# A change to a kernel

A Trainium2 kernel in raw Bass. Each change is traced through the code before it is run; then its result is given, and at the end why.

## The inputs

From the reference program:

~~~python
kernel_name = 'mk_gnn_preln_d1_gnn_r8_c4ee98'
_drawn_inputs = setup_inputs
def setup_inputs(seed: int=0):
    np.random.seed(seed)
    _w = jnp.asarray
    def _rec_inputs():
        import jax
        import jax.numpy as jnp
        _gk = jax.random.key(seed)
        x = -0.000202 + 1 * jax.random.normal(jax.random.fold_in(_gk, 1), (6250, 128), jnp.float32)
        src = jax.random.randint(jax.random.fold_in(_gk, 2), (200000,), 0, 6250, jnp.int32)
        dst = jnp.minimum((6250 * jax.random.uniform(jax.random.fold_in(_gk, 3), (200000,)) ** 2.0).astype(jnp.int32), 49999)
        _o = jnp.argsort(dst, stable=True)
        src = src[_o]
        dst = dst[_o]
        edge_attr_4 = -0.000107899 + 1.00008 * jax.random.normal(jax.random.fold_in(_gk, 11), (200000, 4), jnp.float32)
        edge_attr_8 = jax.random.uniform(jax.random.fold_in(_gk, 12), (200000, 8), jnp.float32, 0.0, 1)
        return (x, src, dst, edge_attr_4, edge_attr_8)
    x, src, dst, edge_attr_4, edge_attr_8 = _rec_inputs()
    def _L0_gnn_setup():
        import jax, jax.numpy as jnp
        import numpy as np
        MUL = 32
        N_NODES = 6250
        N_EDGES = 100000
        R3 = np.sqrt(3.0).astype(np.float32)
        key = jax.random.key(seed)
        ks = jax.random.split(key, 12)
        inp = {}
        inp['node_feats'] = jax.random.normal(ks[0], (N_NODES, 4 * MUL), dtype=jnp.float32)
        inp['edge_attrs'] = jax.random.normal(ks[1], (N_EDGES, 4), dtype=jnp.float32)
        inp['edge_feats'] = jax.random.uniform(ks[2], (N_EDGES, 8), dtype=jnp.float32)
        inp['edge_index'] = jax.random.randint(ks[3], (2, N_EDGES), 0, N_NODES)
        inp['W_up_s'] = jax.random.normal(ks[4], (MUL, MUL), dtype=jnp.float32)
        inp['W_up_v'] = jax.random.normal(ks[5], (MUL, MUL), dtype=jnp.float32)
        inp['A1'] = jax.random.normal(ks[6], (8, 64), dtype=jnp.float32) / np.sqrt(8.0)
        inp['b1'] = jnp.zeros((64,), dtype=jnp.float32)
        inp['A2'] = jax.random.normal(ks[7], (64, 64), dtype=jnp.float32) / np.sqrt(64.0)
        inp['b2'] = jnp.zeros((64,), dtype=jnp.float32)
        inp['A3'] = jax.random.normal(ks[8], (64, 4 * MUL), dtype=jnp.float32) * (10.0 * np.sqrt(6.0 / (64 + 4 * MUL)))
        inp['W_out_s'] = jax.random.normal(ks[9], (2 * MUL, MUL), dtype=jnp.float32)
        inp['W_out_v'] = jax.random.normal(ks[10], (2 * MUL, MUL), dtype=jnp.float32)
        return inp
    _L0_gnn_all = _L0_gnn_setup()
    _L0_gnn_in = {k: v for k, v in _L0_gnn_all.items() if k in ('W_up_s', 'W_up_v', 'A1', 'b1', 'A2', 'b2', 'A3', 'W_out_s', 'W_out_v')}
    del _L0_gnn_all
    return {'x': x, 'src': src, 'dst': dst, 'edge_attr_4': edge_attr_4, 'edge_attr_8': edge_attr_8, 'L0_gnn_W_up_s': _L0_gnn_in['W_up_s'], 'L0_gnn_W_up_v': _L0_gnn_in['W_up_v'], 'L0_gnn_A1': _L0_gnn_in['A1'], 'L0_gnn_b1': _L0_gnn_in['b1'], 'L0_gnn_A2': _L0_gnn_in['A2'], 'L0_gnn_b2': _L0_gnn_in['b2'], 'L0_gnn_A3': _L0_gnn_in['A3'], 'L0_gnn_W_out_s': _L0_gnn_in['W_out_s'], 'L0_gnn_W_out_v': _L0_gnn_in['W_out_v']}
def setup_inputs(seed=0):
    import zlib
    import numpy as np
    out = dict(_drawn_inputs(seed))
    spreads = {'L0_gnn_b1': (0.0, 0.1), 'L0_gnn_b2': (0.0, 0.1)}
    factors = {}
    for name, (base, spread) in spreads.items():
        noise = np.random.default_rng([zlib.crc32(name.encode()), seed]).standard_normal(out[name].shape)
        drawn = base * np.exp(spread * noise) if base else spread * noise
        out[name] = jnp.asarray(drawn.astype(out[name].dtype))
    for name, factor in factors.items():
        out[name] = (out[name] * factor).astype(out[name].dtype)
    return out
~~~

## The kernel

This version passes the check below. Parts that the changes do not touch are left out, as marked.

~~~python
from contextlib import ExitStack
import numpy as np
import concourse.bass as bass
from concourse import mybir
F32, I32 = mybir.dt.float32, mybir.dt.int32
ALU, ACT, AX = mybir.AluOpType, mybir.ActivationFunctionType, mybir.AxisListType
P = 128
MUL = 32
F = 4 * MUL
HID = 64
EF = 8
N_NODES, N_EDGES = 6250, 200000
NT = -(-N_NODES // P)
NPAD = NT * P
CT = 7
NCH = NT // CT
PIECES = [(0, 4), (4, 3)]
GROUP = 2 * P
QT = 4
QUADS = 4
OW = QT
TILES = QT * QUADS
BLOCK = TILES * P
BODY = 4
QB = BODY * QUADS
NB = -(-N_EDGES // (BLOCK * 2)) * 2
NJ = -(-NB // BODY)
NBP = NJ * BODY
LAST_QUADS = (NB - (NJ - 1) * BODY) * QUADS
LAST_OCTS = LAST_QUADS // 2
LAST_BLOCKS = LAST_QUADS // QUADS
RING = 2 * QUADS
HBUF = 2
NW = NB * BLOCK // GROUP
HT = TILES // 2
EPAD = NBP * BLOCK
W = 32
GP = 112
XW = NPAD + W
MAX_ROUNDS = NPAD // W + 1
PICK_SLOT = QT * RING - 1
SINGLE_SLOT = PICK_SLOT + 1
SINGLE_PART = P // BODY
PICKS = QB // RING
PICK_STEPS = 6
PICK_LAG = RING - PICK_STEPS
PICK_BLOCKS = [NT * c // PICK_STEPS for c in range(PICK_STEPS + 1)]
SLOTS = 2
MSG_SLOTS = 4
HOT_SLOTS = 4
OCTS = QB // 2
CH = 2 * F
OUT_LAG = 2
EPS = 1e-5
MLP_HALF = HT * P // 2
EF_ROWS = 48
MLP_WEIGHT_LOADS = 4
OCT_EDGES = 2 * QT * P
LAST_EDGES = N_EDGES - (NJ - 1) * BODY * BLOCK
MSG_CREDIT = RING
SCATTER_CREDIT = MSG_SLOTS
W_CREDIT = RING
SUMS_CREDIT = 2
TURN_CREDIT = 2
OUT_CREDIT = 2
ADD_CREDIT = 2 * OW
SRC_CREDIT = 16
PICKED_CREDIT = 1
PAIR_CREDIT = 1
def quad_tiles(p):
    o, half = divmod(p, 2)
    begins = [o * OCT_EDGES + w * GROUP + half * P for w in range(OW)]
    return sum(b < LAST_EDGES for b in begins)
def quad_gathers(p):
    if p == QB - 1:
        return QT - 2
    return QT - 1 if p % RING == RING - 1 else QT
def quad_slot(p):
    return QT * (p % RING) + (1 if p == QB - 1 else 0)
def gnn_layer_kernel(nc, x, xT, src, dst, dst_groups, picks, singles, attr, efT, W_up, A1, A2, A3, biases, W_out, outT):
    table = nc.dram_tensor("node_table", (NPAD, F), F32, kind="Internal").ap()
    starts_dram = nc.dram_tensor("window_starts", (1, NW), F32, kind="Internal").ap()
    spans_dram = nc.dram_tensor("window_spans", (1, NW), F32, kind="Internal").ap()
    ctx = ExitStack()
    with ctx:
        def sb(name, shape, dt=F32):
            return ctx.enter_context(nc.sbuf_tensor(name, shape, dt))
        def pb(name, shape):
            return ctx.enter_context(nc.psum_tensor(name, shape, F32))
        def sem(name):
            return ctx.enter_context(nc.semaphore(name))
        xT_sb = sb("xT_sb", [P, XW])
        center = sb("center", [P, P])
        w_up = sb("w_up", [F, F])
# ... lines 95 to 98 left out
        w_out = sb("w_out", [P, 2, F])
        identity = sb("identity", [P, P])
# ... lines 101 to 119 left out
        scaled_eps = sb("scaled_eps", [P, 1])
        std = sb("std", [P, NT])
        rstd = sb("rstd", [P, NT])
        rows = sb("rows", [P, SINGLE_SLOT + 1, F])
        msgs = sb("msgs", [P, MSG_SLOTS, QT, 2, F])
        onehot = sb("onehot", [P, HOT_SLOTS, HT, 4, W])
        rel = sb("rel", [P, HT])
        sums = sb("sums", [P, 2, CH + F])
# ... lines 128 to 136 left out
        src_in = sb("src_in", [P, BODY, TILES], I32)
        x_sb = sb("x_sb", [P, NT, F])
        tab_sb = sb("tab_sb", [P, NT, F])
        pick = x_sb
        relu_c = msgs[:].rearrange("p a b c d -> p (a b c d)")[:, 0:2 * CT * P].rearrange("p (b n) -> p b n", b=2)
        dst_g = h2[:].rearrange("p a b c -> p (a b c)")[0:GP, 0:NW // GP * GROUP].bitcast(I32).rearrange("p (g e) -> p g e", e=GROUP)
        ps_mlp = pb("ps_mlp", [P, 2, MLP_HALF])
        psw = pb("psw", [P, 2, 512])
        edge_w = psw[:].rearrange("p a b -> p (a b)")[:, QT * F // 2:QT * F // 2 + QT * F]
# ... lines 146 to 154 left out
        src_first = sem("src_first")
# ... lines 156 to 160 left out
        out_loaded = sem("out_loaded")
        center_built = sem("center_built")
        identity_built = sem("identity_built")
# ... lines 164 to 176 left out
        rounds_step = sem("rounds_step")
        edge_zeroed = sem("edge_zeroed")
        out_scaled = sem("out_scaled")
        round_step = sem("round_step")
        ef_loaded = [sem(f"ef_loaded{b}") for b in range(BODY)]
        attr_loaded = [sem(f"attr_loaded{b}") for b in range(BODY)]
        src_loaded = [sem(f"src_loaded{b}") for b in range(BODY)]
        gathered = [sem(f"gathered{p}") for p in range(QB)]
# ... lines 185 to 213 left out
        with nc.Block() as block:
            @block.sync
            def _(sp):
                for b in range(BODY):
                    sp.dma_start(src_in[:, b, :], src[b, :, :]).then_inc(src_first, 16)
                for c in range(NCH):
                    cols = slice(c * CT * P, (c + 1) * CT * P)
                    sp.dma_start(xT_sb[:, cols], xT[:, cols]).then_inc(xT_loaded[c], 16)
                    sp.dma_start(x_sb[:, c * CT:(c + 1) * CT, :],
                                 x[cols, :].rearrange("(t p) f -> p t f", p=P)).then_inc(x_loaded[c], 16)
                    if c == 1:
                        sp.dma_start(dst_g, dst_groups).then_inc(dst_loaded, 16)
                for c in range(NCH):
                    for k, (t0, nt) in enumerate(PIECES):
                        t = c * CT + t0
                        sp.wait_ge(table_piece[k], c + 1)
                        sp.dma_start(table[t * P:(t + nt) * P, :].rearrange("(t p) f -> p t f", p=P),
                                     tab_sb[:, t:t + nt, :]).then_inc(table_stored, 16)
                    if c == 1:
                        sp.wait_ge(groups_reduced, 3)
                        sp.dma_start(starts_dram.rearrange("a (p g) -> (a p) g", p=GP),
                                     group_stats[:, 0, :]).then_inc(groups_stored, 16)
                        sp.dma_start(spans_dram.rearrange("a (p g) -> (a p) g", p=GP),
                                     group_span[:, :]).then_inc(groups_stored, 16)
                sp.wait_ge(src_first, 16 * BODY)
            @block.gpsimd
            def _(pool):
                def variance(c):
                    pool.wait_ge(bn_done, c + 1)
                    n = slice(c * CT, (c + 1) * CT)
                    pool.tensor_tensor(mean_gap[:, n], bn[:, n, 1], bn[:, n, 4], ALU.subtract).then_inc(stats_step, 1)
                    pool.tensor_tensor(m2_sum[:, n], bn[:, n, 2], bn[:, n, 5], ALU.add).then_inc(stats_step, 1)
                    pool.wait_ge(stats_step, 5 * c + 1)
                    pool.tensor_tensor(gap_sq[:, n], mean_gap[:, n], mean_gap[:, n], ALU.mult).then_inc(stats_step, 1)
                    pool.wait_ge(stats_step, 5 * c + 3)
                    pool.tensor_scalar(gap_sq[:, n], gap_sq[:, n], F / 4.0, None, ALU.mult).then_inc(stats_step, 1)
                    pool.wait_ge(stats_step, 5 * c + 4)
                    pool.tensor_tensor(var_sum[:, n], gap_sq[:, n], m2_sum[:, n], ALU.add).then_inc(stats_step, 1)
                pool.memset(center[:, :], -1.0 / P).then_inc(center_built, 1)
                pool.wait_ge(center_built, 1)
                pool.affine_select(out=center[:, :], in_=center[:, :], compare_op=ALU.not_equal, fill=1.0 - 1.0 / P,
                                   base=0, pattern=[[-1, P]], channel_multiplier=1).then_inc(center_built, 1)
                pool.memset(identity[:, :], 0.0).then_inc(identity_built, 1)
                pool.wait_ge(identity_built, 1)
                pool.affine_select(out=identity[:, :], in_=identity[:, :], compare_op=ALU.not_equal, fill=1.0,
                                   base=0, pattern=[[-1, P]], channel_multiplier=1).then_inc(identity_built, 1)
                pool.iota(iota_i[:, :], pattern=[[1, W]], base=0, channel_multiplier=0).then_inc(iota_built, 1)
                pool.iota(node_i[:, :], pattern=[[P, NT]], base=0, channel_multiplier=1).then_inc(iota_built, 1)
                pool.memset(offset[:, :], 0.0).then_inc(iota_built, 1)
                pool.memset(scaled_eps[:, :], MUL * EPS).then_inc(iota_built, 1)
                pool.memset(xT_sb[:, NPAD:XW], 0.0).then_inc(edge_zeroed, 1)
                for c in range(NCH):
                    variance(c)
                pool.wait_ge(groups_stored, 32)
                pool.dma_start(span_row[:, :], spans_dram).then_inc(groups_back, 16)
                pool.dma_start(start_row[:, :], starts_dram).then_inc(groups_back, 16)
                pool.dma_start(start_all[:, :], starts_dram.broadcast_to([P, NW])).then_inc(groups_back, 16)
                pool.wait_ge(out_loaded, 16)
                pool.tensor_scalar(w_out[:, :, :], w_out[:, :, :], 0.1 * (2.0 * MUL) ** -0.5, None,
                                   ALU.mult).then_inc(out_scaled, 1)
                pool.wait_ge(out_scaled, 1)
                s3 = slice(3 * MUL, 4 * MUL)
                pool.tensor_scalar(w_out[s3, 1, 0:MUL], w_out[s3, 1, 0:MUL], 3.0 ** -0.5, None,
                                   ALU.mult).then_inc(out_scaled, 1)
                pool.wait_ge(out_scaled, 2)
                pool.wait_ge(identity_built, 2)
                pool.wait_ge(edge_zeroed, 1)
            @block.scalar
            def _(act):
                act.dma_start(w_up[:, :], W_up).then_inc(up_loaded, 16)
                act.dma_start(a1_bd[:, :], A1).then_inc(mlp_loaded, 16)
                act.dma_start(a2_bd[:, :], A2).then_inc(mlp_loaded, 16)
                act.dma_start(a3_bd[:, :], A3).then_inc(mlp_loaded, 16)
                act.dma_start(biases_sb[:, :], biases).then_inc(mlp_loaded, 16)
                act.dma_start(w_out[:, :, :], W_out).then_inc(out_loaded, 16)
                act.wait_ge(iota_built, 4)
                act.activation(warm[:, :], offset[:, :], ACT.Sqrt)
                def relu(c):
                    for k, (t0, nt) in enumerate(PIECES):
                        act.wait_ge(centered, 2 * c + k + 1)
                        if c >= 2:
                            act.wait_ge(up_done, 2 * (c - 2) + k + 1)
                        act.activation(relu_c[:, c % 2, t0 * P:(t0 + nt) * P], psc[:, k, 0:nt * P],
                                       ACT.Relu).then_inc(relu_done, 1)
                    n = slice(c * CT, (c + 1) * CT)
                    act.wait_ge(stats_step, 5 * (c + 1))
                    act.activation(std[:, n], var_sum[:, n], ACT.Sqrt, scale=MUL / F, bias=scaled_eps[:, 0:1]).then_inc(std_done, 1)
                def table_rows(c):
                    act.wait_ge(rstd_done, c + 1)
                    t0, nt = PIECES[0]
                    act.wait_ge(up_done, 2 * c + 1)
                    for t in range(c * CT + t0, c * CT + t0 + nt):
                        last = act.activation(tab_sb[:, t, :], psu[c % 2][:, 0, (t - c * CT) * P:(t - c * CT + 1) * P],
                                              ACT.Copy, scale=rstd[:, t:t + 1])
                    last.then_inc(table_piece[0], 1)
                relu(0)
                for c in range(NCH):
                    if c + 1 < NCH:
                        relu(c + 1)
                    table_rows(c)
            @block.vector
            def _(dve):
                def stats(c):
                    dve.wait_ge(x_loaded[c], 16)
                    for t in range(c * CT, (c + 1) * CT):
                        last = dve.bn_stats(bn[:, t, :], x_sb[:, t, :])
                    last.then_inc(bn_done, 1)
                def invert(c):
                    n = slice(c * CT, (c + 1) * CT)
                    dve.wait_ge(std_done, c + 1)
                    dve.reciprocal(rstd[:, n], std[:, n]).then_inc(rstd_done, 1)
                def table_rows(c):
                    t0, nt = PIECES[1]
                    n = slice(c * CT + t0, c * CT + t0 + nt)
                    dve.wait_ge(rstd_done, c + 1)
                    dve.wait_ge(up_done, 2 * c + 2)
                    dve.tensor_tensor(tab_sb[:, n, :], psu[c % 2][:, 1, 0:nt * P].rearrange("p (t f) -> p t f", f=F),
                                      rstd[:, n].unsqueeze(2).broadcast_to([P, nt, F]), ALU.mult).then_inc(table_piece[1], 1)
                def place_iota():
                    dve.wait_ge(iota_built, 4)
                    dve.wait_ge(up_done, 2 * NCH)
                    dve.tensor_copy(node_ps, node_i[:, :])
                    dve.tensor_copy(iota_ps, iota_i[:, :]).then_inc(rounds_step, 1)
                def count_rounds():
                    dve.wait_ge(groups_back, 48)
                    dve.tensor_reduce(span_max[:, :], span_row[:, :], AX.X, ALU.max).then_inc(rounds_step, 1)
                    dve.wait_ge(rounds_step, 2)
                    dve.tensor_copy(span_int[:, :], span_max[:, :]).then_inc(rounds_step, 1)
                    dve.wait_ge(rounds_step, 3)
                    dve.tensor_scalar(span_windows[:, :], span_int[:, :], W.bit_length() - 1, None,
                                      ALU.arith_shift_right).then_inc(rounds_step, 1)
                    dve.wait_ge(rounds_step, 4)
                    dve.tensor_scalar(rounds_sb[:, :], span_windows[:, :], 1.0, float(MAX_ROUNDS),
                                      ALU.add, ALU.min).then_inc(rounds_step, 1)
                    dve.wait_ge(rounds_step, 5)
                stats(0)
                stats(1)
                invert(0)
                dve.wait_ge(dst_loaded, 16)
                dve.tensor_reduce(group_stats[:, 0, :], dst_g, AX.X, ALU.min).then_inc(groups_reduced, 1)
                for c in range(NCH):
                    table_rows(c)
                    if c + 2 < NCH:
                        stats(c + 2)
                    if c + 1 < NCH:
                        invert(c + 1)
                    if c == 1:
                        dve.tensor_reduce(group_stats[:, 1, :], dst_g, AX.X, ALU.max).then_inc(groups_reduced, 1)
                        dve.wait_ge(groups_reduced, 2)
                        dve.tensor_tensor(group_span[:, :], group_stats[:, 1, :], group_stats[:, 0, :],
                                          ALU.subtract).then_inc(groups_reduced, 1)
                place_iota()
                count_rounds()
            @block.tensor
            def _(pe):
                pe.wait_ge(center_built, 2)
                def center_chunk(c):
                    pe.wait_ge(xT_loaded[c], 16)
                    for k, (t0, nt) in enumerate(PIECES):
                        if c >= 1:
                            pe.wait_ge(relu_done, 2 * (c - 1) + k + 1)
                        n0 = (c * CT + t0) * P
                        nc.tensor.matmul(psc[:, k, 0:nt * P], center[:, :], xT_sb[:, n0:n0 + nt * P],
                                         start=True, stop=True).then_inc(centered, 1)
                def up_chunk(c):
                    for k, (t0, nt) in enumerate(PIECES):
                        pe.wait_ge(relu_done, 2 * c + k + 1)
                        if c >= 2:
                            pe.wait_ge(table_piece[k], c - 1)
                        for t in range(nt):
                            last = nc.tensor.matmul(psu[c % 2][:, k, t * P:(t + 1) * P],
                                                    relu_c[:, c % 2, (t0 + t) * P:(t0 + t + 1) * P],
                                                    w_up[:, :], start=True, stop=True)
                        last.then_inc(up_done, 1)
                center_chunk(0)
                pe.wait_ge(up_loaded, 16)
                for c in range(NCH):
                    if c + 1 < NCH:
                        center_chunk(c + 1)
                    up_chunk(c)
                pe.wait_ge(mlp_loaded, 16 * MLP_WEIGHT_LOADS)
        rounds = nc.values_load(rounds_sb[0:1, 0:1], min_val=1, max_val=MAX_ROUNDS)
        with nc.Fori(0, rounds):
            with nc.Block() as block:
                @block.sync
                def _(sp):
# ... lines 400 to 411 left out
                    def claim_singles(j):
                        sp.wait_ge(list_loaded, j * 16 + 16)
                        sp.sem_inc(singles_claimed, 1)
                        sp.wait_ge(msgs_ready, j * QB + MSG_CREDIT)
                        sp.sem_inc(singles_claimed, 1)
                    def gather_singles(b):
# ... lines 418 to 421 left out
                        for e, node in enumerate(nodes, e0):
                            sp.dma_start(rows[e:e + 1, SINGLE_SLOT, :], table[bass.ds(node, 1), :]
                                         ).then_inc(singles_gathered[b], 16)
                    def load_block(j, b):
                        last_quad = b * QUADS + QUADS - 1
                        sp.wait_ge(gathered[last_quad], j * 16 * quad_gathers(last_quad) + 16 * quad_gathers(last_quad))
                        load_src(j + 1, b)
                        sp.wait_ge(l1_done, j * BODY + b + 1)
                        load_ef(j + 1, b)
                        sp.wait_ge(onehot_ready, j * OCTS + 2 * b + 2)
                        load_attr(j + 1, b)
# ... lines 433 to 435 left out
                    def load_picks(j, i):
                        sp.dma_start(picks_in[:, i, :], picks[bass.ds(j, 1), :].broadcast_to([P, P])).then_inc(picks_loaded, 16)
                    load_list(0)
                    load_picks(0, 0)
# ... lines 440 to 444 left out
                    sp.wait_ge(picks_loaded, 16)
                    load_picks(1, 1)
                    sp.wait_ge(table_stored, 16 * NCH * len(PIECES))
                    with sp.Fori(0, NJ - 1) as j:
                        claim_singles(j)
                        for b in range(BODY):
                            gather_singles(b)
                            if b == BODY - 1:
                                load_list(j + 1)
                            if b > 0:
                                load_block(j, b - 1)
                            if b % 2 == 1:
                                next_picks(j, b // 2)
                        load_block(j, BODY - 1)
                    sp.wait_ge(list_loaded, 16 * NJ)
                    sp.wait_ge(picks_loaded, 16 * NJ * PICKS)
                    for b in range(BODY):
                        sp.wait_ge(src_loaded[b], 16 * NJ)
                        sp.wait_ge(ef_loaded[b], 16 * NJ)
                        sp.wait_ge(attr_loaded[b], 32 * NJ)
                    for p in range(QB):
                        sp.wait_ge(gathered[p], (NJ - 1) * 16 * quad_gathers(p) + 16 * quad_tiles(p))
                    for b in range(BODY):
                        sp.dma_start(src_in[:, b, :], src[b, :, :]).then_inc(src_again, 16)
                    sp.wait_ge(src_again, 16 * BODY)
                @block.gpsimd
                def _(pool):
                    pool.wait_ge(table_stored, 16 * NCH * len(PIECES))
                    def gather(j, p, tiles=QT):
                        b, k = divmod(p, QUADS)
                        if k == 0:
                            pool.wait_ge(src_loaded[b], j * 16 + 16)
                        pool.wait_ge(msgs_ready, j * QB + p + 1)
                        pool.sem_inc(slots_claimed, 1)
                        for t in range(tiles):
                            at = QT * k + t
                            pool.indirect_dma_start(
                                out=rows[:, quad_slot(p) + t, :], out_offset=None, in_=table,
                                in_offset=bass.IndirectOffsetOnAxis(ap=src_in[:, b, at:at + 1], axis=0),
                            ).then_inc(gathered[p], 16)
                    with pool.Fori(0, NJ - 1) as j:
                        for p in range(QB):
                            gather(j, p, quad_gathers(p))
                    for p in range(LAST_QUADS):
                        gather(NJ - 1, p, quad_tiles(p))
                    for p in range(QB):
                        pool.wait_ge(gathered[p], (NJ - 1) * 16 * quad_gathers(p) + 16 * quad_tiles(p))
                    pool.dma_reset()
                @block.scalar
                def _(act):
                    act.sem_inc(h2_ready, PAIR_CREDIT)
                    act.sem_inc(sums_copied, SUMS_CREDIT)
                    act.sem_inc(turned_copied, TURN_CREDIT)
                    def silu_1(j, b):
                        act.wait_ge(l1_done, j * BODY + b + 1)
                        act.wait_ge(l2_done, j * BODY + b + PAIR_CREDIT)
                        act.activation(h1[:, :, :], ps_mlp[:, :, :], ACT.Silu, bias=biases_sb[:, 0:1]).then_inc(h1_ready, 1)
                    def silu_2(j, b):
                        act.wait_ge(l2_done, j * BODY + b + 1 + PAIR_CREDIT)
                        act.wait_ge(w_ready, j * QB + QUADS * b + QUADS)
                        act.activation(h2[:, b % HBUF, :, :], ps_mlp[:, :, :], ACT.Silu, bias=biases_sb[:, 1:2]).then_inc(h2_ready, 1)
                    def copy_sums(j, o, picks=True):
                        act.wait_ge(scatter_done, j * QB + 2 * o + 2 + SCATTER_CREDIT)
                        act.wait_ge(sums_turned, j * OCTS + o + 1)
                        k = o % (RING // 2)
                        cols = CH + F if picks and k < PICK_STEPS // 2 else CH
                        if cols > CH:
                            act.wait_ge(pick_used, (j * PICKS + o // (RING // 2)) * PICK_STEPS + 2 * k + 2)
                            act.wait_ge(picked, (j * PICKS + o // (RING // 2)) * 2 + (1 if k == 2 else 0) + PICKED_CREDIT)
                        act.activation(sums[:, o % 2, 0:cols], pss[:, o % 2, 0:cols], ACT.Copy).then_inc(sums_copied, 1)
                    def copy_turned(j, o):
                        act.wait_ge(sums_turned, j * OCTS + o + 1 + TURN_CREDIT)
                        act.wait_ge(out_ready, j * OCTS + o + 1)
                        act.activation(sums_t[:, o % 2], pst.rearrange("p (k n) -> p k n", k=2),
                                       ACT.Copy).then_inc(turned_copied, 1)
                    def iteration(j, first=False, last=False):
                        for o in range(LAST_OCTS if last else OCTS):
                            b, h = divmod(o, 2)
                            ahead = (j, b + 1) if b + 1 < BODY else (j + 1, 0)
                            before = not (first and o == 0)
                            if before:
                                copy_sums(j, o - 1, not last)
                            if not (last and b + 1 >= LAST_BLOCKS):
                                (silu_1 if h == 0 else silu_2)(*ahead)
                            if before:
                                copy_turned(j, o - 1)
                    silu_1(0, 0)
                    silu_2(0, 0)
                    iteration(0, first=True)
                    with act.Fori(1, NJ - 1) as j:
                        iteration(j)
                    iteration(NJ - 1, last=True)
                    copy_sums(NJ - 1, LAST_OCTS - 1, False)
                    copy_turned(NJ - 1, LAST_OCTS - 1)
                @block.vector
                def _(dve):
# ... lines 541 to 580 left out
                    def place_picked(j, i, n):
                        dve.wait_ge(sums_copied, j * OCTS + i * RING // 2 + 2 + n + SUMS_CREDIT)
                        dve.wait_ge(picked, (j * PICKS + i) * 2 + n + PICKED_CREDIT)
                        so_far = rows[:, PICK_SLOT, :] if n else sums[:, 1, CH:CH + F]
                        dve.tensor_tensor(rows[:, PICK_SLOT, :], so_far, sums[:, 0, CH:CH + F],
                                          ALU.add).then_inc(picked, 1)
                        if n:
                            dve.wait_ge(picked, (j * PICKS + i) * 2 + 2 + PICKED_CREDIT)
                    def messages(j, p, tiles, singles):
                        dve.wait_ge(gathered[p], j * 16 * quad_gathers(p) + 16 * tiles)
                        if singles:
                            for b in range(BODY):
                                dve.wait_ge(singles_gathered[b], j * 16 * SINGLE_PART + 16 * SINGLE_PART)
                        dve.wait_ge(w_ready, j * QB + p + 1 + W_CREDIT)
                        dve.wait_ge(scatter_done, j * QB + p + 1)
                        g = rows[:, quad_slot(p):quad_slot(p) + QT, :].rearrange("p t (c u) -> p t c u", c=4)
                        m = msgs[:, p % MSG_SLOTS].rearrange("p t k (c u) -> p t k c u", c=4)
                        w = edge_w.rearrange("p (t k c u) -> p t k c u", t=QT, k=2, c=2)
                        dve.tensor_tensor(m[:, :, :, 0, :], g[:, :, 0, :].unsqueeze(2).broadcast_to([P, QT, 2, MUL]),
                                          w[:, :, :, 0, :], ALU.mult)
                        dve.tensor_tensor(m[:, :, :, 1:4, :],
                                          g[:, :, 1:4, :].unsqueeze(2).broadcast_to([P, QT, 2, 3, MUL]),
                                          w[:, :, :, 1, :].unsqueeze(3).broadcast_to([P, QT, 2, 3, MUL]),
                                          ALU.mult).then_inc(msgs_ready, 1)
                    def load_starts(j, o):
                        return nc.values_load_multi_w_load_instructions(
# ... lines 607 to 615 left out
                    def iteration(j, first=False, last=False):
                        for p in range(LAST_QUADS if last else QB):
                            g = p // 2 + 1
                            half, r = divmod(p, RING)
                            ahead = (j + g // OCTS, g % OCTS) if not (last and 2 * g >= LAST_QUADS) else None
                            o = p // 2 - OUT_LAG
                            if p % 2 == 0 and not (first and o < 0):
                                starts = load_starts(j, o)
                                for i in range(OW):
                                    add_window(j, o, i, starts[i])
                            if not last and r in (RING - 3, RING - 1):
                                place_picked(j, half, (r - RING + 3) // 2)
                            messages(j, p, quad_tiles(p) if last else quad_gathers(p), not last and p == QB - 1)
                            if not last and r >= PICK_LAG:
                                dve.wait_ge(pick_used, (j * PICKS + half) * PICK_STEPS + r - PICK_LAG + 1)
                                pick_blocks(j * PICKS + half + 1, (half + 1) % 2, r - PICK_LAG)
                            if ahead and p % 2 == 0:
                                relative(*ahead)
                                equal(*ahead)
                            elif ahead:
                                scale(*ahead)
# ... lines 637 to 730 left out
                    def iteration(j, first=False, last=False):
                        for p in range(LAST_QUADS if last else QB):
                            o, half = divmod(p, 2)
                            b, q = divmod(p, QUADS)
                            ahead = (j, b + 1) if b + 1 < BODY else (j + 1, 0)
                            if half == 1 and not (first and o == 0):
                                project(j, o - 1)
                            if half == 0 and not (last and b + 1 >= LAST_BLOCKS):
                                (layer_1 if q == 0 else layer_2)(*ahead)
                            if p + 1 < (LAST_QUADS if last else QB):
                                layer_3(j, p + 1)
                            elif not last:
                                layer_3(j + 1, 0)
                            scatter(j, p)
                            if half == 0 and not (first and o == 0):
                                turn(j, o - 1)
                            if not last and p % RING < PICK_STEPS:
                                pick_rows(j, p)
# ... lines 749 to 762 left out
            def _(sp):
                sp.dma_start(outT, xT_sb[:, 0:NPAD]).then_inc(out_stored, 16)
                sp.wait_ge(out_stored, 16)
FEATURES = np.concatenate([np.arange(MUL)] + [MUL + 3 * np.arange(MUL) + i for i in range(3)])
WEIGHT_COLUMNS = np.concatenate([MUL * k + np.arange(MUL) for k in (0, 2, 1, 3)])
# ... lines 768 to 772 left out
def kernel(x, src, dst, edge_attr_4, edge_attr_8, L0_gnn_W_up_s, L0_gnn_W_up_v, L0_gnn_A1, L0_gnn_b1, L0_gnn_A2,
# ... lines 774 to 779 left out
    x_pad = np.pad(x, ((0, NPAD - N_NODES), (0, 0)))
    dst_pad = np.pad(dst, (0, pad), mode="edge")
    octs = lambda a: a.reshape(NBP, OCTS // BODY, OW, 2, P, -1).transpose(0, 1, 3, 2, 4, 5)
    tiles = lambda a: np.ascontiguousarray(octs(a).reshape(NBP, TILES, P, -1).transpose(0, 2, 1, 3).reshape(NBP, P, -1))
# ... lines 784 to 787 left out
    a1, a2, a3 = np.asarray(L0_gnn_A1), np.asarray(L0_gnn_A2), np.asarray(L0_gnn_A3)[:, WEIGHT_COLUMNS]
    out_s, out_v = np.asarray(L0_gnn_W_out_s), np.asarray(L0_gnn_W_out_v)
    arrays = {
        "x": x_pad,
        "xT": np.ascontiguousarray(x_pad[:, FEATURES].T),
        "src": senders,
        "picks": picks,
# ... lines 795 to 805 left out
        "biases": np.ascontiguousarray(np.tile(np.stack([np.asarray(L0_gnn_b1), np.asarray(L0_gnn_b2)], axis=1), (2, 1))),
# ... lines 807 to 811 left out
    args = {n: nc.dram_tensor(f"in_{n}", a.shape, mybir.dt.from_np(a.dtype), kind="ExternalInput").ap()
            for n, a in arrays.items()}
    outT = nc.dram_tensor("out_T", (F, NPAD), F32, kind="ExternalOutput").ap()
# ... lines 815 to 821 left out
~~~

## The check

Each version is built for the chip and then run in the instruction-level simulator with its race detector on. The run must end, and the outputs must be finite and agree with the reference within bounds. A version can fail by a data race, a semaphore race, a deadlock, NaN or inf, wrong values, a read of memory that it has not written, or a refusal by the build. The simulator fills memory that was never written with NaN and refuses most reads of bytes that still belong to an earlier tile.

## Change 1, to the kernel above

~~~diff
--- before.py
+++ after.py
@@ -57,6 +57,11 @@
 MLP_WEIGHT_LOADS = 4
 OCT_EDGES = 2 * QT * P
 LAST_EDGES = N_EDGES - (NJ - 1) * BODY * BLOCK
+RAW_QUADS = 6
+RAW_TILES = RAW_QUADS * QT
+RAW_BATCHES = RAW_QUADS // 2
+RB = 2 * QT
+RAW_BETWEEN = (3, 3, 4, 3, 3, 3, 5)
 MSG_CREDIT = RING
 SCATTER_CREDIT = MSG_SLOTS
 W_CREDIT = RING
@@ -121,6 +126,15 @@
         std = sb("std", [P, NT])
         rstd = sb("rstd", [P, NT])
         rows = sb("rows", [P, SINGLE_SLOT + 1, F])
+        first_rows = sb("first_rows", [P, RAW_TILES, F])
+        raw_bn = sb("raw_bn", [P, RAW_TILES, 6])
+        raw_mean = sb("raw_mean", [P, RAW_TILES])
+        raw_gap = sb("raw_gap", [P, RAW_TILES])
+        raw_sq = sb("raw_sq", [P, RAW_TILES])
+        raw_m2 = sb("raw_m2", [P, RAW_TILES])
+        raw_var = sb("raw_var", [P, RAW_TILES])
+        raw_std = sb("raw_std", [P, RAW_TILES])
+        raw_rstd = sb("raw_rstd", [P, RAW_TILES])
         msgs = sb("msgs", [P, MSG_SLOTS, QT, 2, F])
         onehot = sb("onehot", [P, HOT_SLOTS, HT, 4, W])
         rel = sb("rel", [P, HT])
@@ -139,6 +153,7 @@
         tab_sb = sb("tab_sb", [P, NT, F])
         pick = x_sb
         relu_c = msgs[:].rearrange("p a b c d -> p (a b c d)")[:, 0:2 * CT * P].rearrange("p (b n) -> p b n", b=2)
+        raw_t = msgs[:].rearrange("p a b c d -> p (a b c d)")[:, 2 * CT * P:2 * CT * P + RB * P].rearrange("p (h n) -> p h n", h=2)
         dst_g = h2[:].rearrange("p a b c -> p (a b c)")[0:GP, 0:NW // GP * GROUP].bitcast(I32).rearrange("p (g e) -> p g e", e=GROUP)
         ps_mlp = pb("ps_mlp", [P, 2, MLP_HALF])
         psw = pb("psw", [P, 2, 512])
@@ -177,6 +192,17 @@
         rounds_step = sem("rounds_step")
         edge_zeroed = sem("edge_zeroed")
         out_scaled = sem("out_scaled")
+        raw_gathered = [sem(f"raw_gathered{q}") for q in range(RAW_QUADS)]
+        raw_step = sem("raw_step")
+        raw_stats = sem("raw_stats")
+        raw_std_done = sem("raw_std_done")
+        raw_inverted = sem("raw_inverted")
+        raw_relu_done = sem("raw_relu_done")
+        raw_turned = sem("raw_turned")
+        raw_copied_act = sem("raw_copied_act")
+        raw_copied_dve = sem("raw_copied_dve")
+        raw_up_done = sem("raw_up_done")
+        raw_scaled = sem("raw_scaled")
         round_step = sem("round_step")
         ef_loaded = [sem(f"ef_loaded{b}") for b in range(BODY)]
         attr_loaded = [sem(f"attr_loaded{b}") for b in range(BODY)]
@@ -262,7 +288,18 @@
                 pool.memset(offset[:, :], 0.0).then_inc(iota_built, 1)
                 pool.memset(scaled_eps[:, :], MUL * EPS).then_inc(iota_built, 1)
                 pool.memset(xT_sb[:, NPAD:XW], 0.0).then_inc(edge_zeroed, 1)
+                def gather_raw(t):
+                    q, i = divmod(t, QT)
+                    b, k = divmod(q, QUADS)
+                    at = QT * k + i
+                    pool.indirect_dma_start(
+                        out=first_rows[:, t, :], out_offset=None, in_=x,
+                        in_offset=bass.IndirectOffsetOnAxis(ap=src_in[:, b, at:at + 1], axis=0),
+                    ).then_inc(raw_gathered[q], 16)
+                pool.wait_ge(src_first, 16 * BODY)
                 for c in range(NCH):
+                    for t in range(sum(RAW_BETWEEN[:c]), sum(RAW_BETWEEN[:c + 1])):
+                        gather_raw(t)
                     variance(c)
                 pool.wait_ge(groups_stored, 32)
                 pool.dma_start(span_row[:, :], spans_dram).then_inc(groups_back, 16)
@@ -306,11 +343,30 @@
                         last = act.activation(tab_sb[:, t, :], psu[c % 2][:, 0, (t - c * CT) * P:(t - c * CT + 1) * P],
                                               ACT.Copy, scale=rstd[:, t:t + 1])
                     last.then_inc(table_piece[0], 1)
+                def raw_relu(k):
+                    n = slice(k * RB, (k + 1) * RB)
+                    act.wait_ge(raw_stats, k + 1)
+                    act.activation(raw_std[:, n], raw_var[:, n], ACT.Sqrt, scale=MUL / F,
+                                   bias=scaled_eps[:, 0:1]).then_inc(raw_std_done, 1)
+                    for t in range(k * RB, (k + 1) * RB):
+                        last = act.activation(first_rows[:, t, :], first_rows[:, t, :], ACT.Relu, bias=raw_mean[:, t:t + 1])
+                    last.then_inc(raw_relu_done, 1)
+                def raw_copy(k):
+                    act.wait_ge(raw_turned, k + 1)
+                    if k >= 1:
+                        act.wait_ge(raw_up_done, k)
+                    act.activation(raw_t[:, 0, :], ps_mlp[:, 0, :], ACT.Copy).then_inc(raw_copied_act, 1)
                 relu(0)
                 for c in range(NCH):
                     if c + 1 < NCH:
                         relu(c + 1)
                     table_rows(c)
+                    if c == NCH - 2:
+                        raw_relu(0)
+                for k in range(RAW_BATCHES):
+                    if k + 1 < RAW_BATCHES:
+                        raw_relu(k + 1)
+                    raw_copy(k)
             @block.vector
             def _(dve):
                 def stats(c):
@@ -346,6 +402,41 @@
                     dve.tensor_scalar(rounds_sb[:, :], span_windows[:, :], 1.0, float(MAX_ROUNDS),
                                       ALU.add, ALU.min).then_inc(rounds_step, 1)
                     dve.wait_ge(rounds_step, 5)
+                def raw_statistics(k):
+                    for q in range(2 * k, 2 * k + 2):
+                        dve.wait_ge(raw_gathered[q], 16 * QT)
+                    n = slice(k * RB, (k + 1) * RB)
+                    for t in range(k * RB, (k + 1) * RB):
+                        last = dve.bn_stats(raw_bn[:, t, :], first_rows[:, t, :])
+                    last.then_inc(raw_step, 1)
+                    dve.wait_ge(raw_step, 7 * k + 1)
+                    dve.tensor_tensor(raw_gap[:, n], raw_bn[:, n, 1], raw_bn[:, n, 4], ALU.subtract).then_inc(raw_step, 1)
+                    dve.tensor_tensor(raw_m2[:, n], raw_bn[:, n, 2], raw_bn[:, n, 5], ALU.add).then_inc(raw_step, 1)
+                    dve.tensor_tensor(raw_mean[:, n], raw_bn[:, n, 1], raw_bn[:, n, 4], ALU.add).then_inc(raw_step, 1)
+                    dve.wait_ge(raw_step, 7 * k + 4)
+                    dve.tensor_tensor(raw_sq[:, n], raw_gap[:, n], raw_gap[:, n], ALU.mult).then_inc(raw_step, 1)
+                    dve.wait_ge(raw_step, 7 * k + 5)
+                    dve.tensor_scalar(raw_sq[:, n], raw_sq[:, n], F / 4.0, None, ALU.mult).then_inc(raw_step, 1)
+                    dve.wait_ge(raw_step, 7 * k + 6)
+                    dve.tensor_tensor(raw_var[:, n], raw_sq[:, n], raw_m2[:, n], ALU.add).then_inc(raw_step, 1)
+                    dve.tensor_scalar(raw_mean[:, n], raw_mean[:, n], -0.5, None, ALU.mult).then_inc(raw_stats, 1)
+                    dve.wait_ge(raw_step, 7 * k + 7)
+                def raw_copy(k):
+                    dve.wait_ge(raw_turned, k + 1)
+                    if k >= 1:
+                        dve.wait_ge(raw_up_done, k)
+                    dve.tensor_copy(raw_t[:, 1, :], ps_mlp[:, 1, :]).then_inc(raw_copied_dve, 1)
+                def raw_scale(k):
+                    n = slice(k * RB, (k + 1) * RB)
+                    dve.wait_ge(raw_std_done, k + 1)
+                    dve.reciprocal(raw_rstd[:, n], raw_std[:, n]).then_inc(raw_inverted, 1)
+                    dve.wait_ge(raw_up_done, k + 1)
+                    dve.wait_ge(raw_inverted, k + 1)
+                    for h in range(2):
+                        n = slice(k * RB + h * QT, k * RB + (h + 1) * QT)
+                        dve.tensor_tensor(first_rows[:, n, :], psw[:, h, :].rearrange("p (t f) -> p t f", f=F),
+                                          raw_rstd[:, n].unsqueeze(2).broadcast_to([P, QT, F]),
+                                          ALU.mult).then_inc(raw_scaled, 1)
                 stats(0)
                 stats(1)
                 invert(0)
@@ -362,8 +453,18 @@
                         dve.wait_ge(groups_reduced, 2)
                         dve.tensor_tensor(group_span[:, :], group_stats[:, 1, :], group_stats[:, 0, :],
                                           ALU.subtract).then_inc(groups_reduced, 1)
+                    if c in (NCH - 4, NCH - 2):
+                        raw_statistics((c - NCH + 4) // 2)
                 place_iota()
+                for k in range(RAW_BATCHES):
+                    raw_copy(k)
+                    if k + 2 < RAW_BATCHES:
+                        raw_statistics(k + 2)
+                    if k >= 1:
+                        raw_scale(k - 1)
                 count_rounds()
+                raw_scale(RAW_BATCHES - 1)
+                dve.wait_ge(raw_scaled, 2 * RAW_BATCHES)
             @block.tensor
             def _(pe):
                 pe.wait_ge(center_built, 2)
@@ -391,6 +492,31 @@
                     if c + 1 < NCH:
                         center_chunk(c + 1)
                     up_chunk(c)
+                def raw_turn(k):
+                    pe.wait_ge(raw_relu_done, k + 1)
+                    if k >= 1:
+                        pe.wait_ge(raw_copied_act, k)
+                        pe.wait_ge(raw_copied_dve, k)
+                    for i in range(RB):
+                        last = nc.tensor.transpose(ps_mlp[:, i // QT, (i % QT) * P:(i % QT + 1) * P],
+                                                   first_rows[:, k * RB + i, :], identity[:, :])
+                    last.then_inc(raw_turned, 1)
+                def raw_up(k):
+                    pe.wait_ge(raw_copied_act, k + 1)
+                    pe.wait_ge(raw_copied_dve, k + 1)
+                    if k >= 1:
+                        pe.wait_ge(raw_scaled, 2 * k)
+                    for i in range(RB):
+                        last = nc.tensor.matmul(psw[:, i // QT, (i % QT) * P:(i % QT + 1) * P],
+                                                raw_t[:, i // QT, (i % QT) * P:(i % QT + 1) * P],
+                                                w_up[:, :], start=True, stop=True)
+                    last.then_inc(raw_up_done, 1)
+                pe.wait_ge(identity_built, 2)
+                raw_turn(0)
+                for k in range(RAW_BATCHES):
+                    if k + 1 < RAW_BATCHES:
+                        raw_turn(k + 1)
+                    raw_up(k)
                 pe.wait_ge(mlp_loaded, 16 * MLP_WEIGHT_LOADS)
         rounds = nc.values_load(rounds_sb[0:1, 0:1], min_val=1, max_val=MAX_ROUNDS)
         with nc.Fori(0, rounds):
@@ -482,7 +608,11 @@
                                 out=rows[:, quad_slot(p) + t, :], out_offset=None, in_=table,
                                 in_offset=bass.IndirectOffsetOnAxis(ap=src_in[:, b, at:at + 1], axis=0),
                             ).then_inc(gathered[p], 16)
-                    with pool.Fori(0, NJ - 1) as j:
+                    for p in range(RAW_QUADS):
+                        pool.sem_inc(gathered[p], 16 * QT)
+                    for p in range(RAW_QUADS, QB):
+                        gather(0, p, quad_gathers(p))
+                    with pool.Fori(1, NJ - 1) as j:
                         for p in range(QB):
                             gather(j, p, quad_gathers(p))
                     for p in range(LAST_QUADS):
@@ -586,14 +716,15 @@
                                           ALU.add).then_inc(picked, 1)
                         if n:
                             dve.wait_ge(picked, (j * PICKS + i) * 2 + 2 + PICKED_CREDIT)
-                    def messages(j, p, tiles, singles):
+                    def messages(j, p, tiles, singles, first):
                         dve.wait_ge(gathered[p], j * 16 * quad_gathers(p) + 16 * tiles)
                         if singles:
                             for b in range(BODY):
                                 dve.wait_ge(singles_gathered[b], j * 16 * SINGLE_PART + 16 * SINGLE_PART)
                         dve.wait_ge(w_ready, j * QB + p + 1 + W_CREDIT)
                         dve.wait_ge(scatter_done, j * QB + p + 1)
-                        g = rows[:, quad_slot(p):quad_slot(p) + QT, :].rearrange("p t (c u) -> p t c u", c=4)
+                        held = first_rows[:, QT * p:QT * p + QT, :] if first else rows[:, quad_slot(p):quad_slot(p) + QT, :]
+                        g = held.rearrange("p t (c u) -> p t c u", c=4)
                         m = msgs[:, p % MSG_SLOTS].rearrange("p t k (c u) -> p t k c u", c=4)
                         w = edge_w.rearrange("p (t k c u) -> p t k c u", t=QT, k=2, c=2)
                         dve.tensor_tensor(m[:, :, :, 0, :], g[:, :, 0, :].unsqueeze(2).broadcast_to([P, QT, 2, MUL]),
@@ -625,7 +756,8 @@
                                     add_window(j, o, i, starts[i])
                             if not last and r in (RING - 3, RING - 1):
                                 place_picked(j, half, (r - RING + 3) // 2)
-                            messages(j, p, quad_tiles(p) if last else quad_gathers(p), not last and p == QB - 1)
+                            messages(j, p, quad_tiles(p) if last else quad_gathers(p), not last and p == QB - 1,
+                                     first and p < RAW_QUADS)
                             if not last and r >= PICK_LAG:
                                 dve.wait_ge(pick_used, (j * PICKS + half) * PICK_STEPS + r - PICK_LAG + 1)
                                 pick_blocks(j * PICKS + half + 1, (half + 1) % 2, r - PICK_LAG)
@@ -788,7 +920,7 @@
     a1, a2, a3 = np.asarray(L0_gnn_A1), np.asarray(L0_gnn_A2), np.asarray(L0_gnn_A3)[:, WEIGHT_COLUMNS]
     out_s, out_v = np.asarray(L0_gnn_W_out_s), np.asarray(L0_gnn_W_out_v)
     arrays = {
-        "x": x_pad,
+        "x": np.ascontiguousarray(x_pad[:, FEATURES]),
         "xT": np.ascontiguousarray(x_pad[:, FEATURES].T),
         "src": senders,
         "picks": picks,
~~~

### Trace

1. The diff, in order.
 - Constants: RAW_QUADS 6, RAW_TILES 24, RAW_BATCHES 3, RB 8, RAW_BETWEEN.
 - SBUF: `first_rows`, `raw_bn` and seven `[P, 24]` tensors. `raw_t` is a view of `msgs`. There are 16 new semaphores.
 - Pool prologue: 24 indirect gathers from `x`, between the `variance` calls.
 - ACT prologue: `raw_relu`, `raw_copy`. DVE prologue: `raw_statistics`, `raw_copy`, `raw_scale`. PE prologue: `raw_turn` into `ps_mlp`, `raw_up` into `psw`.
 - Pool loop: quads 0..5 of trip 0 become `sem_inc(gathered[p], 64)`, and trip 0 is peeled.
 - DVE `messages`: reads `first_rows` for those quads.
 - Host: `x` gets its columns permuted by FEATURES.

2. Space and bounds. `first_rows` takes 24*512 = 12288 B a partition and the rest 576 + 7*96 = 1248 B. The visible large tensors (`xT_sb`, `x_sb`, `tab_sb` near 25 KB each; `rows`, `msgs`, `onehot` near 16 KB each) leave ample room, though the whole total cannot be formed. `msgs` holds 4*4*2*128 = 4096 floats; `relu_c` takes 0..1791 and `raw_t` 1792..2815. They are disjoint and inside.

3. Does the permuted `x` break the old statistics? `x_sb` feeds `bn_stats`; the two half statistics are combined with `F / 4.0`, which equals 64*64/128. Any split into two 64s gives the same total, so order does not matter. `xT` already used FEATURES, so raw rows now have the feature order that `w_up` expects.

4. Arithmetic of a raw row. `raw_mean` = (m1+m4)*(-0.5), the negative mean, used as the Relu bias: relu(x-mean), as `center` gives. The std uses the same scale and bias as the table. The transpose gives [feature, edge], the matmul with `w_up` gives [edge, F], then multiplication by `raw_rstd`. This is the table row of the gathered sender.

5. Gather indices. `gather_raw(t)` has q = t//4, b,k = divmod(q,4), at = 4k+i, the same column as `gather`. Tile 0 is block 0 column 0; tile 23 is q=5, b=1, column 7. `pool.wait_ge(src_first, 16 * BODY)` demands all four loads, so the indices are in. 3+3+4+3+3+3+5 = 24 tiles are issued. Each `raw_gathered[q]` collects 4*16 = 64, and DVE waits for the full 64.

6. Can the prologue lock between Pool and DVE? DVE at c=3 wants quads 0 and 1 (tiles 0..7): tiles 0..9 are issued before `variance(2)`, whose `bn_done` comes from `stats(2)` at c=0. At c=5 it wants tiles up to 15, issued before `variance(4)`. Quads 4 and 5 are issued before `variance(6)`, fed by `stats(6)` at c=4. No cycle.

7. `raw_step`: bn 1, three ops to 4, squares 5, scaled 6, variance 7. The waits 7k+1, +4, +5, +6, +7 are right for k=0,1,2 (last value 21). Each same-engine read comes after its writer's count. Is `raw_var` ready when ACT sees `raw_stats`? The increment sits on the later mean scaling; the Trainium skill's PSUM page says VectorE's queue is strict FIFO, and the increment rides on a completed engine instruction behind it.

8. In-place use of `first_rows`. DMA write, `bn_stats` read, then ACT Relu after `raw_stats`. PE reads after `raw_relu_done`. DVE overwrites only after `raw_up_done` k+1, which PE issues after `raw_turn(k)`; the TensorE page has matmuls completing in program order. Closed.

9. Batches by hand.
 - PE: turn0, turn1 (relu 2, copies 1), up0, turn2 (relu 3, copies 2), up1 (copies 2, scaled 2), up2 (copies 3, scaled 4).
 - DVE: copy0, stats2, copy1, scale0, copy2, scale1, count_rounds, scale2.
 - ACT: relu0, relu1, copy0, relu2, copy1, copy2.
 - Relu1 needs stats 2, done at c=5. Copy1 needs turned 2 and up 1. Scale0 follows, so up1 gets scaled 2. Copy2 needs turned 3 and up 2, both available. Scale1 gives 4, which up2 needs; scale2 closes 6. No wait points backwards.

10. PSUM reuse. `ps_mlp` is two banks: ACT reads bank 0, DVE bank 1, and the next turn waits for both. `psw` is rewritten after both scale increments. `raw_t` is rewritten after `raw_up_done` k.

11. Aliases of `psc`, `psu`, `node_ps`, `iota_ps` are left out. If `psc` lies on `ps_mlp`, `raw_turn(0)` waits for `raw_relu(0)`, which ACT issues after `relu(6)`, the last `psc` read. If `psu` lies on `psw`, `raw_up(0)` waits for both copies, which follow both `table_rows(6)`. `psu[0]` on `ps_mlp` would be exposed, since `raw_relu(0)` precedes ACT's `table_rows(6)`; no printed line shows that. `iota_ps` must outlive the loop, where `ps_mlp` is wholly used, so it is not there; whether it touches `psw` is not printed.

12. Loop semaphores. `gathered[p]` for p<6 gets 64 = 16*`quad_gathers(p)`, so later totals agree, the final one at (NJ-1)*64 + 64 included. Can a trip-1 DMA meet a trip-0 wait? `gather(1, p)` needs `msgs_ready` 16+p+1 with credit 8, hence message 8+p of trip 0 done, past DVE's wait. SP's early wait is on `gathered[3]`; `gather(1, 0)` first needs `src_loaded[0]` 32, raised by SP's load after that wait.

13. Lost waits. Quads 6 and 7 no longer follow the `src_loaded[1]` wait of quad 4. Their trip-0 indices come from `src_first`, or from `src_again` in later rounds, each waited for before its block ends. SP's early `load_src(1, 0)` overwrites block 0, which trip 0 no longer gathers. Block 1 is still guarded by `gathered[7]`. `slots_claimed` ends 6 lower; no printed line waits on it.

14. Unwritten rows? At j=0, messages 0..5 read `first_rows` 0..23, all scaled. Quad 6 reads slots 24..27, quad 7 28..31, written by their gathers and `place_picked`. Quad 8 gathers slots 0..3 before they are read. In later rounds `first_rows` is unchanged, as nothing printed in the loop writes it.

15. Weighing. Every printed chain closes. The riskiest new access is PE's write of `ps_mlp` and `psw` beside the old prologue readers, ordered by `pe.wait_ge(raw_relu_done, k + 1)` and the two copy waits; the hidden alias lines and `slots_claimed` keep some doubt. The forecast is a pass.

Verdict before the run: it passes the check (chance of passing: 80 in 100).

### Result

The version failed with a data race.

~~~text
RaceCondition: Serialization hazard (Pool instruction with Q7 core 6 reading SBUF partitions 96-111 then Pool instruction with Q7 core 0 reading SBUF partitions 96-111): the earlier instruction completes at semaphore $140 >= 64 and engine Pool has only waited for $140 >= 0 when the current instruction issues; two Q7 cores both reading, or both writing, the same 16 SBUF partitions at the same time can corrupt data and hang the Pool engine (seen on trn2 hardware). Make the Pool engine wait for the earlier instruction's completion before it issues the current one.
Earlier instruction:
I-183 :  PL DMACopy out=[dt.float32@first_rows_set+1408:[[3072, 128], [1, 128]]] in=[dt.float32@in_x_set:[[128, 6272], [1, 128]], dt.int32@src_in_set+11:[[64, 128], [1, 1]], R[Pool_last_index_181]] queue=qPoolDynamic mode=Copy oob_is_err=True cce_op=AluOpType.bypass single_packet=False ant_dge_precooked=False  update:S[raw_gathered2]+=16
Current instruction:
I-263 :  PL TensorScalarPtr wait:S[out_scaled]>=1 out=[dt.float32@w_out_set+24704:[[256, 32], [1, 32]]] in=[dt.float32@w_out_set+24704:[[256, 32], [1, 32]], 0.5773502691896257] op0=AluOpType.mult reverse0=False op1=AluOpType.bypass reverse1=False apply_transpose=False is_tensor_scalar_addr=False is_scalar_tensor_tensor=False is_tensor_tensor_scan=False negate_second_output=False  update:S[out_scaled]++1
~~~

## Trying a fix

The message pairs two Pool instructions. The earlier, I-183, writes `first_rows` at 1408 = 11*128 with index `src_in+11`, so it is `gather_raw(11)`, which raises `raw_gathered2`. Core 6 reads its indices on partitions 96-111. The current one, I-263, works on `w_out` at 24704 = 96*256 + 128: the scaling of `w_out[s3, 1, 0:MUL]`. Its operand starts at partition 96, so core 0 takes 96-111. Pool waits for `out_scaled`, but for no `raw_gathered`: required 64, waited 0. Only DVE waits there. The new gathers before this old scaling set it off. All 24 gathers share the exposure, so Pool needs all six counts at 16 * QT. Just before the shifted scaling is enough: the `variance` operations and first `w_out` scaling start at partition 0, keeping each core on its own partitions.

~~~diff
--- before.py
+++ after.py
@@ -310,4 +310,6 @@
                                    ALU.mult).then_inc(out_scaled, 1)
                 pool.wait_ge(out_scaled, 1)
+                for q in range(RAW_QUADS):
+                    pool.wait_ge(raw_gathered[q], 16 * QT)
                 s3 = slice(3 * MUL, 4 * MUL)
                 pool.tensor_scalar(w_out[s3, 1, 0:MUL], w_out[s3, 1, 0:MUL], 3.0 ** -0.5, None,
~~~

Each `raw_gathered[q]` receives four increments of 16, so the six waits reach exactly 64 and cover all 24 gathers before core 0 touches partitions 96-111. The gathers are already issued and depend on nothing later, so no cycle arises; no space or semaphore is added. A second fault could still show in the left-out aliases of `psc`, `psu`, `iota_ps` or a left-out use of `slots_claimed`. Those doubts are moderate, and a pass is likelier. Chance of passing: 82 in 100.

The patched version stopped with an error in the simulator.

~~~text
RuntimeError: Attempt to update semaphore #167 gathered0 in software dma but it must start at 0 and instead its value is 64
~~~

### A second try, on top of the first

The first fault is gone: the Serialization hazard no longer shows, and a fault in the loop that it hid now does. Pool runs `pool.sem_inc(gathered[p], 16 * QT)` for quads 0..5, so `gathered0` holds 4 * 16 = 64 when its first software DMA, in `gather(1, 0)`, updates it. The message demands a start at 0, as the Trainium skill's DMA page also asks. The same slip lies on `gathered` 1 to 5. A repair can let only gathers raise these semaphores and lower every printed threshold for quads 0..5 by 64: SP's `load_block` (quad 3 there), both final waits, and DVE's `messages`. In trip 0 `messages` needs no such wait, since its rows come from the finished prologue. One helper, `gathered_count`, keeps the totals alike; a separate credit semaphore would still need these changes.

~~~diff
--- before.py
+++ after.py
@@ -83,4 +83,7 @@
 def quad_slot(p):
     return QT * (p % RING) + (1 if p == QB - 1 else 0)
+def gathered_count(j, p, tiles):
+    held = 16 * QT if p < RAW_QUADS else 0
+    return j * (16 * quad_gathers(p)) + (16 * tiles - held)
 def gnn_layer_kernel(nc, x, xT, src, dst, dst_groups, picks, singles, attr, efT, W_up, A1, A2, A3, biases, W_out, outT):
     table = nc.dram_tensor("node_table", (NPAD, F), F32, kind="Internal").ap()
@@ -553,5 +556,5 @@
                     def load_block(j, b):
                         last_quad = b * QUADS + QUADS - 1
-                        sp.wait_ge(gathered[last_quad], j * 16 * quad_gathers(last_quad) + 16 * quad_gathers(last_quad))
+                        sp.wait_ge(gathered[last_quad], gathered_count(j, last_quad, quad_gathers(last_quad)))
                         load_src(j + 1, b)
                         sp.wait_ge(l1_done, j * BODY + b + 1)
@@ -592,5 +595,5 @@
                         sp.wait_ge(attr_loaded[b], 32 * NJ)
                     for p in range(QB):
-                        sp.wait_ge(gathered[p], (NJ - 1) * 16 * quad_gathers(p) + 16 * quad_tiles(p))
+                        sp.wait_ge(gathered[p], gathered_count(NJ - 1, p, quad_tiles(p)))
                     for b in range(BODY):
                         sp.dma_start(src_in[:, b, :], src[b, :, :]).then_inc(src_again, 16)
@@ -611,6 +614,4 @@
                                 in_offset=bass.IndirectOffsetOnAxis(ap=src_in[:, b, at:at + 1], axis=0),
                             ).then_inc(gathered[p], 16)
-                    for p in range(RAW_QUADS):
-                        pool.sem_inc(gathered[p], 16 * QT)
                     for p in range(RAW_QUADS, QB):
                         gather(0, p, quad_gathers(p))
@@ -621,5 +622,5 @@
                         gather(NJ - 1, p, quad_tiles(p))
                     for p in range(QB):
-                        pool.wait_ge(gathered[p], (NJ - 1) * 16 * quad_gathers(p) + 16 * quad_tiles(p))
+                        pool.wait_ge(gathered[p], gathered_count(NJ - 1, p, quad_tiles(p)))
                     pool.dma_reset()
                 @block.scalar
@@ -720,5 +721,6 @@
                             dve.wait_ge(picked, (j * PICKS + i) * 2 + 2 + PICKED_CREDIT)
                     def messages(j, p, tiles, singles, first):
-                        dve.wait_ge(gathered[p], j * 16 * quad_gathers(p) + 16 * tiles)
+                        if not first:
+                            dve.wait_ge(gathered[p], gathered_count(j, p, tiles))
                         if singles:
                             for b in range(BODY):
~~~

Every `gathered` semaphore is now first raised by a gather, from 0. For quads 0..5, trip j ends at 64 * j, which matches every lowered threshold. SP's trip-0 wait becomes 0, harmless because trip 0 gathers nothing from block 0, and `gather(1, 0)` still follows `src_loaded[0]`. Space is unchanged. The risks are a left-out line that uses `gathered` or `slots_claimed`, and a further hidden race in the loop; a pass stays likelier. Chance of passing: 80 in 100.

The patched version passed the check.

The runs confirm both cures together in the simulator; the patched version was not run on a chip. Both faults are cured, and the change is kept. The first try's "All 24 gathers share the exposure" is false: `bn_done` 7 follows `raw_statistics(0)`, so quads 0 and 1 were already ordered and their two waits add nothing. Given up is any overlap of the other 16 gathers with the second scaling; scaling `w_out`, together with its waits on `out_scaled`, ahead of the gathers is an alternative that was not run.

## Why change 1 failed

The deciding rule is that two Q7 cores must not both read, or both write, the same 16 partitions at once; it comes from the message. The Trainium skill's GPSIMD page adds that consecutive Pool instructions are no barrier between Q7 cores. Before the change, the same scaling stood with no indirect gather ahead of it in the prologue. A chip is exposed to corruption or a hang whenever the two overlap.

The second fault has its own rule: a semaphore that a software DMA raises must stand at 0 at its first software DMA use. Before the change nothing but the gathers is seen to raise these counts, so each started at 0. Equal totals do not satisfy this rule, because it concerns the value before the first gather.

The trace in hindsight. No step visited the pair. Step 5 closed the gathers with "DVE waits for the full 64", which orders DVE and not Pool. Step 6 asked only whether Pool and DVE lock up; it never went on to the Pool instructions after the last `variance(c)`.

The placements it looked at (`stats(6)` at c=4, the second `raw_statistics` at c=5) show that Pool's last `bn_done` wait leaves quads 2 to 5 unordered. The code also shows no `pool.wait_ge` on `raw_gathered`, and an `s3` operand that starts at another partition than the gathers' index operands.

Step 12 covered the second fault only by its totals. It added 64 for `gathered[p]` and found the later waits in agreement, but did not ask what value the first DMA would find.

Step 15 ranked the PSUM reuse as the riskiest access. Its "Every printed chain closes" was false, because no Pool wait closed the chain from the gathers of quads 2 to 5 to the second `w_out` scaling. The counts in steps 5 and 7 (24 tiles, the `raw_step` values) hold.

To carry over. When indirect gathers are added on Pool ahead of existing Pool compute, look for a later Pool operand that starts at another partition, and check that Pool itself is ordered after the gathers' completion semaphores, since a DVE wait on them need not order Pool. When gathers are replaced by a plain increment, check also that the semaphore is still 0 at its first DMA, not only that the totals agree.
